# A change to a kernel

A Trainium2 kernel in raw Bass. Each change is traced through the code before it is run; then its result is given, and at the end why.

## The inputs

From the reference program:

~~~python
kernel_name = 'mk_prb_d2_jaxref_r8_9a049a'
~~~

The reference program's inputs, by name, type and shape:

~~~text
L0_attn_u: float32 [2, 2048, 128]
L0_attn_w_in: float32 [384, 128]
L0_attn_b_in: float32 [384]
L0_attn_conv_w: float32 [384, 3]
L0_attn_conv_b: float32 [384]
L0_attn_w1: float32 [64, 33]
L0_attn_b1: float32 [64]
L0_attn_w2: float32 [256, 64]
L0_attn_b2: float32 [256]
L0_attn_filt_bias: float32 [2, 128]
L0_attn_filt_decay: float32 [2, 128]
L0_attn_w_out: float32 [128, 128]
L0_attn_b_out: float32 [128]
L0_ffn_router_w: float32 [128, 8]
L0_ffn_router_bias: float32 []
L0_ffn_gate_w: float32 [8, 128, 64]
L0_ffn_up_w: float32 [8, 128, 64]
L0_ffn_down_w: float32 [8, 64, 128]
L0_ffn_s_gate_w: float32 [128, 256]
L0_ffn_s_up_w: float32 [128, 256]
L0_ffn_s_down_w: float32 [256, 128]
L1_attn_wq: float32 [128, 128]
L1_attn_bq: float32 [128]
L1_attn_wk: float32 [128, 128]
L1_attn_bk: float32 [128]
L1_attn_wv: float32 [128, 128]
L1_attn_bv: float32 [128]
L1_attn_wo: float32 [128, 128]
L1_attn_bo: float32 [128]
L1_ffn_W_A: float32 [8, 64, 128]
L1_ffn_W_B: float32 [8, 256, 64]
L1_ffn_W_up: float32 [8, 256, 128]
L1_ffn_W_down: float32 [8, 128, 256]
~~~

## The kernel

This version passes the check below. Parts that the changes do not touch are left out, as marked.

~~~python
import math
import numpy as np
import concourse.bass as bass
from concourse import mybir
from contextlib import ExitStack
F32 = mybir.dt.float32
F32R = mybir.dt.float32r
I32 = mybir.dt.int32
ALU = mybir.AluOpType
ACT = mybir.ActivationFunctionType
AX = mybir.AxisListType
P = 128
B, L, D = 2, 2048, 128
NI = L // P
T = B * NI
TOK = B * L
CH = 512
NCH = TOK // CH
TPC = CH // P
# ... lines 20 to 29 left out
E1, R1, F1W = 8, 64, 256
M1 = E1 * F1W // P
PAIRS = E1 // 2
EPS = 1e-5
HALVES = 2
GT = T // HALVES
BT = 2 * TPC
NBT = T // BT
SCAP = T * P
XROWS = 8 * SCAP + 8 * P
NB = (2 * T * P + E1 * (P - 1)) // P
NP = -(-NB // 2)
LISTED = (0, *(2 * ((2 * BT * P * (n + 1) - E1 * (P - 1)) // P // 2) for n in range(NBT - 1)), NB)
OLD_END = LISTED[NBT - 1] // 2 + E1 // 2
YFIRST = NB * P + 8
YROWS = YFIRST + 2 * T * P
RING = 5
RW = D + 2
YBUFS = 9
PER_SLOT = 3
ZPARTS = 12
COMP_AT = (1, 3, 5, 7)
UP_HI_AT, UP_LO_AT = 3, 4
WA_AT, WQKV_AT = 5, 7
WEIGH_AT = (16, 22)
ATT_B, ATT_A = 12, 14
# ... lines 56 to 62 stand in the diff
SCATTER_FROM = (30, 42, 54, 66)
ROWS_FROM = 54
SCATTERS = (3, 3, 2, 2, 3, 3)
COUNT_BANK = (3, 3, 5, 5)
COUNT_AT = (16, 16, 17, 16)
ARENA_WORDS = 53000
ARENA_AT = 16640
Z_AT = 10
TURNS_BEFORE = {2: (2,), 4: (3,), 6: (4,), 7: (5,), 8: (6,), 9: (7,)}
ALL_ON_ACT = 2
TURNED_BY = 9
BIAS_IN, BIASES_IN = 7, 13
RT_STEPS = (22, 23, 24, 25, 26, 27, 28, 29)
MAGIC = 12582912.0
PI2_HI = 6.28125
PI2_LO = 2 * math.pi - PI2_HI
PI_IN = 3.1415925
def hyena_moe_program(nc, x, w_inT, conv_rows, peT, w1T, b1, w2b, fdec, fbias, w_outT, b_out,
                      rout_w, rout_b, gate0, up0, down0, wqkv, bkv, bq, wo, bo, w_a, w_at, w_b, w_up, w_dn,
                      dft_f, dft_i, turn_f, turn_i, negt, ident, before, heads, edges,
                      tri, ones, steps, places, spare, out):
    wexp = nc.dram_tensor("expert_weights", (T, 8, P), F32, kind="Internal").ap()
    xnt_dram = [nc.dram_tensor(f"normed_{part}", (P, TOK), F32, kind="Internal").ap() for part in ("hi", "lo")]
    xrows = nc.dram_tensor("expert_rows", (XROWS, RW), F32, kind="Internal").ap()
    yrows = nc.dram_tensor("result_rows", (YROWS, D), F32, kind="Internal").ap()
    ctx = ExitStack()
    with ctx:
        words = [0]
        arena = nc.alloc_sbuf_tensor_at("arena", [P, ARENA_WORDS], F32, offset=ARENA_AT)
        def region(n):
            at = words[0]
            words[0] += -(-n // 8) * 8
            assert words[0] <= ARENA_WORDS, words[0]
            return at
# ... lines 97 to 144 left out
        X = view(rX, T, D)
# ... lines 146 to 155 left out
        ZT = view(rY, 2, CH)
# ... lines 157 to 159 left out
        YT = view(rF + 4096, CH), view(rH + 8192, CH)
# ... lines 161 to 194 left out
        VT = view(rY + 3072, 2, CH)
# ... lines 196 to 198 left out
        YG = view(rA, GT, 2, D)
# ... lines 200 to 203 left out
        ATT = view(l0 + 2048, 2, CH)
        QPS = view(rV, NCH, CH)
        ATTT = view(rY + 3072, 2, CH)
# ... lines 207 to 212 left out
        GE, GT1 = view(rY, BT, 8, 8), view(rY + 512, BT, 8, 8)
# ... lines 214 to 216 left out
        TOPS, RNK1 = view(rY + 1280, 2, T), view(rY + 1344, BT, 8)
        FIRST, SECOND = view(rY + 1408, T, 8), view(rY + 1664, T, 8)
        PAD = view(rY + 1920, 4, 4 + BT, 8)
        POS = view(rY + 2304, BT, 8)
        TMP1 = view(rY + 2368, GT, 8)
        W1ST, W2ND = view(rY + 2496, T), view(rY + 2528, T)
# ... lines 223 to 254 left out
        XT0H, XT0L = split_view("normed_chunk", rW + 512, 2, CH)
        WB0 = view(rW + 2560, M0, CH)
        SG0 = view(rG + 2 * TOK - CH, CH)
        AM0 = view(l0 + 3336, CH), view(rI + 2560, CH)
        assert l0 + 3336 + CH <= rY
        DN_FLAT = view(rW + 512, E1 * 2 * P)
        QEX = view(rI + 3072, 2, CH)
        XRB = view(rI + 4096, RING, 2, RW)
        AMT = view(rI + 4096 + RING * 2 * RW, 2, 4, P)
        YB = view(rW + 2560, YBUFS, 2, D)
        KTHF = view(rW + 2560 + YBUFS * 2 * D, RING, 2)
        DEST = view(rW + 2560 + YBUFS * 2 * D + 16, NP, 2).bitcast(I32)
        assert 2560 + YBUFS * 2 * D + 16 + 2 * NP <= 5120 and 2 * RING <= 16
# ... lines 268 to 271 left out
        BANKS = [ctx.enter_context(nc.psum_tensor(f"banks{n}", [P, 2 * CH], F32)) for n in range(4)]
        PS = [BANKS[n // 2][:, CH * (n % 2):CH * (n % 2 + 1)] for n in range(8)]
# ... lines 274 to 382 left out
        rows_out = [sem(f"rows_out_{bt}") for bt in range(NBT)]
# ... lines 384 to 395 left out
        st_rows = [sem(f"st_rows_{n}") for n in range(YBUFS)]
        dest_in = sem("dest_in")
        ld_back = [sem(f"ld_back_{n}") for n in range(GT // TPC)]
        combined = sem("combined")
# ... lines 400 to 409 left out
        y_sum = sem("y_sum")
# ... lines 411 to 431 left out
        def due(s, at):
            c, rest = divmod(s - at, N0)
            return c - 1 if rest == 0 and 0 <= c - 1 < NCH else None
        def odd_due(s, at):
            c = due(s, at)
            return c // 2 if c is not None and c % 2 else None
# ... lines 438 to 446 left out
        def query_due(s, later):
            last = due(s, LAST_QUERY_AT + later)
            c = due(s, QUERY_AT + later)
# ... lines 450 to 452 left out
        def turn_of(n):
            return ATT_ORDER.index(n)
# ... lines 455 to 462 left out
        def rows_stored(i):
            return 16 * sum(blocks(n) for n in range(i % YBUFS, i + 1, YBUFS))
        def last_use(end, n):
            return end - 1 - (end - 1 - n) % YBUFS
        def shares():
            rows, results, of_slot = 2 * BT * 2, 0, {}
            for slot in range(ROWS_FROM, SLOTS):
                known = 2 * BT * (3 if slot < SCATTER_FROM[3] else 4)
                n = min(PER_SLOT, known - rows)
                made = sum(blocks(i) for i in range(min(max(slot - PAIR0 - 1, 0), NP)))
                late = sum(blocks(i) for i in range(min(max(slot - PAIR0 - YBUFS - 1, 0), NP)))
                m = max(min(PER_SLOT - n, made - results), late - results, 0)
                if slot >= PAIR0 + NP:
# ... lines 476 to 483 left out
        def _(sp):
            sp.dma_start(IDENT, ident).then_inc(ld_ident, 16)
            for n in range(4):
                sp.dma_start(X[:, 8 * n:8 * n + 8, :], x[:, 8 * n:8 * n + 8, :]).then_inc(ld_x[n], 16)
# ... lines 488 to 499 left out
            for to, part in zip(xnt_dram, (XNTH, XNTL)):
                sp.dma_start(to, part.bitcast(F32)).then_inc(st_xnt, 16)
# ... lines 502 to 528 left out
            def load_chunk(c):
                for to, part in zip((XT0H, XT0L), xnt_dram):
                    sp.dma_start(to[:, c % 2, :].bitcast(F32), part[:, CH * c:CH * (c + 1)]).then_inc(ld_xnt[c % 2], 16)
# ... lines 532 to 534 left out
                    sp.dma_start(WB0[64 * e2:64 * e2 + 64, m, :].rearrange("p (t a) -> p t a", a=P),
                                 src.partition_broadcast(64)).then_inc(ld_wexp0[m], 16)
            load_chunk(0)
            load_chunk(1)
            sp.wait_ge(split_hi, 2)
            sp.wait_ge(split_lo, 2)
            sp.wait_ge(w_in, 2 * NJ)
            for m in range(M0):
                load_weights(0, m)
            sp.wait_ge(s3_mm, 2 * NI)
            sp.dma_start(DW0, down0).then_inc(ld_w0, 16)
            for c in range(1, NCH):
                for m in range(M0):
                    sp.wait_ge(weighted, M0 * (c - 1) + m + 1)
                    load_weights(c, m)
                if c + 1 < NCH:
                    sp.wait_ge(u_mm, N0 * c)
                    load_chunk(c + 1)
            sp.wait_ge(u_mm, N0 * NCH)
            sp.dma_start(DN_FLAT, w_dn).then_inc(ld_dn, 16)
            def load_rows(i):
                if opens_stage(i):
                    sp.wait_ge(table_in, stage_of(i) + 1)
                    sp.wait_ge(rows_out[stage_of(i)], 16 * 2 * BT)
                if i >= RING:
                    sp.wait_ge(xt_mm, i - RING + 1)
                    sp.wait_ge(dest_in, i - RING + 1)
# ... lines 562 to 584 stand in the diff
            sp.wait_ge(st_out, 16 * NCH)
        @block.gpsimd
        def _(pool):
            done = [0]
            def link(ins):
                done[0] += 1
                ins.then_inc(pool_chain, 1)
                pool.wait_ge(pool_chain, done[0])
            def root(n):
                pool.wait_ge(ln_var, n + 1)
                if n == 0:
                    pool.wait_ge(fill_set, 2)
                rs = RSTD[:, 8 * n:8 * n + 8]
                nc.gpsimd.tensor_tensor(out=rs, in0=rs, in1=HALF[:, 0, :], op=ALU.pow).then_inc(ln_rstd, 1)
            pool.wait_ge(ld_res, 32)
            for d in range(3):
                pool.wait_ge(spread_in, d + 1)
                nc.gpsimd.tensor_tensor(out=tap(WRES, d), in0=WIN, in1=CWB[:, d, :], op=ALU.mult).then_inc(pool_chain, 1)
                done[0] += 1
            root(0)
            pool.wait_ge(wres_hi, 1)
            nc.gpsimd.tensor_tensor(out=WRESL, in0=WRES, in1=WRESH.bitcast(F32), op=ALU.subtract).then_inc(wres_lo, 1)
            root(1)
            bias = RBIAS[:, 0, :]
            link(nc.gpsimd.tensor_tensor(out=bias, in0=CWB[:, 0, :], in1=CWB[:, 1, :], op=ALU.add))
            link(nc.gpsimd.tensor_tensor(out=bias, in0=bias, in1=CWB[:, 2, :], op=ALU.add))
# ... lines 611 to 628 left out
            for n in range(NCH):
                ins = nc.gpsimd.tensor_tensor(out=X[:, TPC * n:TPC * (n + 1), :], in0=X[:, TPC * n:TPC * (n + 1), :],
# ... lines 631 to 647 left out
            for n, (whole, hi, lo) in enumerate(((GW0, GWH0, GWL0), (UW0, UWH0, UWL0))):
# ... lines 649 to 660 left out
            def scatter(n):
                for i in range(sent[0], min(sent[0] + n, 2 * T)):
                    t, k = divmod(i, 2)
                    if t % BT == 0 and k == 0:
                        pool.wait_ge(slot_in, t // BT + 1)
                    if i == 0:
                        pool.wait_ge(xrows_zero, 16 * ZPARTS)
                    pool.indirect_dma_start(
                        out=xrows, out_offset=bass.IndirectOffsetOnAxis(ap=SLOT[:, k, t:t + 1], axis=0),
                        in_=XNF[:, t, :], in_offset=None).then_inc(rows_out[t // BT], 16)
                sent[0] = max(sent[0], min(sent[0] + n, 2 * T))
            placed = [(i, n) for i in range(NP) for n in range(blocks(i))]
            share = shares()
            stored = [0]
            def results(m):
                for i, n in placed[stored[0]:stored[0] + m]:
# ... lines 677 to 679 left out
                    pool.indirect_dma_start(
                        out=yrows, out_offset=bass.IndirectOffsetOnAxis(ap=DEST[:, i, n:n + 1], axis=0),
                        in_=YB[:, i % YBUFS, n, :], in_offset=None).then_inc(st_rows[i % YBUFS], 16)
                stored[0] += m
            for slot in range(SLOTS):
                c = due(slot, 2)
                if c is not None:
# ... lines 687 to 705 left out
                c = due(slot, 5)
                if c is not None:
                    pool.wait_ge(ln1_xn, c + 1)
                    xs = X[:, TPC * c:TPC * (c + 1), :]
                    nc.gpsimd.tensor_tensor(out=xs, in0=xs, in1=BO.unsqueeze(1).broadcast_to((P, TPC, D)),
                                            op=ALU.add).then_inc(bo_in, 1)
                bt = odd_due(slot, 16)
                if bt is not None:
                    pool.wait_ge(tops_in, bt + 1)
                    tops = TOPS[:, :, BT * bt:BT * (bt + 1)]
                    nc.gpsimd.tensor_tensor(out=tops, in0=tops,
                                            in1=HALF[:, 1, 0:1].unsqueeze(1).broadcast_to((P, 2, BT)),
                                            op=ALU.pow).then_inc(root_in, 1)
                for first in SCATTER_FROM[0:2]:
# ... lines 720 to 725 left out
        def _(act):
# ... lines 727 to 729 left out
            def normalise0(j):
                act.wait_ge(ln_nmr, j // 2 + 1)
                for t in range(TPC * j, TPC * (j + 1)):
                    ins = nc.scalar.activation(XN[:, t, :], X[:, t, :], ACT.Identity, scale=RSTD[:, t:t + 1],
                                               bias=NMR[:, t:t + 1])
                ins.then_inc(ln_xn[1], 1)
            def transposed_hi(j):
                act.wait_ge(lnt_done, j + 1)
                nc.scalar.activation(XNTH[:, CH * j:CH * (j + 1)], PS[4 + j % 4][:, :], ACT.Copy)\
                  .then_inc(xnt_hi, 1)
            for n, to in enumerate((CWB[:, 0, :], CWB[:, 1, :], CWB[:, 2, :], BINB, CBB)):
# ... lines 741 to 802 left out
            for n, (whole, hi) in enumerate(((GW0, GWH0), (UW0, UWH0))):
# ... lines 804 to 820 left out
            def normalise1(j):
# ... lines 822 to 824 left out
                for t in range(TPC * j, TPC * (j + 1)):
                    ins = nc.scalar.activation(XNF[:, t, 0:D], X[:, t, :], ACT.Identity, scale=RSTD[:, t:t + 1],
# ... lines 827 to 862 left out
            def attention_copy(n):
                at = turn_of(n)
# ... lines 865 to 877 left out
            for slot in range(SLOTS):
                st, m = divmod(slot, N0)
                i = slot - PAIR0
                if 0 <= i + 1 < NP:
# ... lines 882 to 887 left out
                for t in range(TPC):
                    c = due(slot, 8 + t)
                    if c is not None:
                        square(TPC * c + t)
                c = due(slot, 5)
                if c is not None:
                    act.wait_ge(xnt1_mm, c + 1)
                    nc.scalar.activation(XNH[:, CH * c:CH * (c + 1)], PS[6], ACT.Copy).then_inc(xn_hi, 1)
# ... lines 896 to 903 left out
                c = due(slot, 3)
                if c is not None:
                    normalise1(c)
                c = query_due(slot, 1)
                if c is not None:
# ... lines 909 to 912 left out
                if 0 <= i < NP:
                    silu_pair(i)
                if 1 <= i <= NP:
                    turned(i - 1)
                c = due(slot, 13)
                if c is not None:
# ... lines 919 to 925 left out
        def _(dve):
            done = [0]
            def link(ins):
                done[0] += 1
                ins.then_inc(dve_chain, 1)
                dve.wait_ge(dve_chain, done[0])
            def stats(t0, n):
                for t in range(t0, t0 + n):
                    ins = nc.vector.bn_stats(out=STAT[:, t, :], in_=X[:, t, :])
# ... lines 935 to 940 left out
            def normed(t, dst):
                return nc.vector.tensor_scalar(out=dst, in0=X[:, t, :], scalar1=MV[:, t, 0:1],
# ... lines 943 to 954 left out
            def chosen(ge, rnk, k):
                link(nc.vector.tensor_reduce(out=rnk, in_=ge, axis=AX.X, op=ALU.add))
# ... lines 957 to 959 left out
            def normalise(dst, src, red, inv, tiny, n):
                link(nc.vector.tensor_reduce(out=red, in_=src, axis=AX.X, op=ALU.add))
# ... lines 962 to 973 left out
            def transposed_lo(j):
                dve.wait_ge(xnt_hi, j + 1)
                at = slice(CH * j, CH * (j + 1))
# ... lines 977 to 1011 left out
            def router0(n, step):
# ... lines 1013 to 1016 left out
                if step == 0:
                    link(nc.vector.tensor_reduce(out=red, in_=log, axis=AX.X, op=ALU.max))
# ... lines 1019 to 1041 left out
            for t in range(T):
# ... lines 1043 to 1059 left out
                if Z_AT <= t < Z_AT + 4:
                    i = t - Z_AT
                    dve.wait_ge(z_mm, i + 1)
                    nc.vector.tensor_scalar(out=ZF[:, CH * i:CH * (i + 1)], in0=PS[4 + i % 2][0:FH, :],
# ... lines 1064 to 1067 left out
                if Z_AT + 4 <= t < Z_AT + 12:
                    half, step = divmod(t - Z_AT - 4, 4)
                    zf, zn = ZF[:, L // 2 * half:L // 2 * (half + 1)], ZN
# ... lines 1071 to 1104 left out
            def residual(j):
# ... lines 1106 to 1108 left out
                xs = X[:, TPC * j:TPC * (j + 1), :]
# ... lines 1110 to 1122 left out
            def spectrum_products(q):
# ... lines 1124 to 1131 left out
                for part, dst in ((0, T1), (1, T2)):
                    h = H[:, part, first:first + GPB, :].unsqueeze(2).broadcast_to((P, GPB, 2, 4 * NI))
# ... lines 1134 to 1145 left out
            def norm_sum(n):
                dve.wait_ge(sq_in, n + 1)
                nc.vector.tensor_reduce(out=LOG1[:, n, :], in_=SQ1[:, n % 2], axis=AX.X, op=ALU.add).then_inc(log1_in, 1)
            def rank(bt, part):
                ts = slice(BT * bt, BT * (bt + 1))
                scores, first, second = LOG1[:, ts, :], FIRST[:, ts, :], SECOND[:, ts, :]
                if part == 0:
                    dve.wait_ge(log1_in, BT * (bt + 1))
                    rank_ties(scores, GE, BT)
                    return
                if part == 1:
                    rank_larger(scores, GE, GT1, BT)
                    return
                link(nc.vector.tensor_reduce(out=RNK1, in_=GE, axis=AX.X, op=ALU.add))
                nc.vector.tensor_scalar(out=first, in0=RNK1, scalar1=1.0, scalar2=None, op0=ALU.is_lt)
                link(nc.vector.tensor_scalar(out=PAD[:, 0, 4:, :], in0=RNK1, scalar1=2.0, scalar2=None, op0=ALU.is_lt))
                nc.vector.tensor_tensor(out=second, in0=PAD[:, 0, 4:, :], in1=first, op=ALU.subtract)
                for n in range(3):
                    by = 1 << n
                    ins = nc.vector.tensor_tensor(out=PAD[:, n + 1, 4:, :], in0=PAD[:, n, 4:, :],
                                                  in1=PAD[:, n, 4 - by:4 + BT - by, :], op=ALU.add)
                    if n < 2:
                        link(ins)
                ins.then_inc(count_in, 1)
                nc.vector.tensor_reduce(out=TOPS[:, 0, ts], in_=scores, axis=AX.X, op=ALU.max)
                link(nc.vector.tensor_tensor(out=POS, in0=scores, in1=second, op=ALU.mult))
                nc.vector.tensor_reduce(out=TOPS[:, 1, ts], in_=POS, axis=AX.X, op=ALU.add).then_inc(tops_in, 1)
            def slots(bt):
                ts = slice(BT * bt, BT * (bt + 1))
                if bt == 0:
                    link(nc.vector.tensor_copy(CARRY, FIRST_ROW[:, 0:8]))
                dve.wait_ge(count_mm, bt + 1)
                link(nc.vector.tensor_tensor(out=BASE, in0=PS[COUNT_BANK[bt]][:, 0:8], in1=CARRY, op=ALU.add))
                nc.vector.tensor_tensor(out=CARRY, in0=PS[COUNT_BANK[bt]][:, 8:16], in1=CARRY, op=ALU.add)
                link(nc.vector.tensor_tensor(out=POS, in0=PAD[:, 3, 3:3 + BT, :],
                                             in1=BASE.unsqueeze(1).broadcast_to((P, BT, 8)), op=ALU.add))
                for k, chosen_one in enumerate((FIRST, SECOND)):
                    link(nc.vector.tensor_tensor(out=TMP1[:, 0:BT, :], in0=POS, in1=chosen_one[:, ts, :], op=ALU.mult))
                    link(nc.vector.tensor_reduce(out=SLOTF[:, k, ts], in_=TMP1[:, 0:BT, :], axis=AX.X, op=ALU.add))
                link(nc.vector.tensor_tensor(out=TMP1[:, 0:BT, :], in0=FIRST[:, ts, :],
                                             in1=STEP[:, 0:8].unsqueeze(1).broadcast_to((P, BT, 8)), op=ALU.mult))
                nc.vector.tensor_reduce(out=XNF[:, ts, D + 1], in_=TMP1[:, 0:BT, :], axis=AX.X, op=ALU.add)
                nc.vector.tensor_copy(XNF[:, ts, D], PLACE[:, ts])
                nc.vector.tensor_copy(SLOT[:, :, ts], SLOTF[:, :, ts]).then_inc(slot_in, 1)
            def tables(k, part):
# ... lines 1191 to 1199 left out
                if part == 0:
                    link(nc.vector.tensor_tensor(out=COUNT, in0=CARRY, in1=FIRST_ROW[:, 0:8], op=ALU.subtract))
                    in_blocks(end2, -(P - 1) / 2 if k < NBT - 1 else (P - 1) / 2)
                    if k == 1:
                        in_blocks(CEIL1, (P - 1) / 2)
                    if k < 2:
                        link(nc.vector.tensor_copy(end1, end2))
                    elif k == 2:
                        link(nc.vector.tensor_tensor(out=end1, in0=end2, in1=CEIL1, op=ALU.min))
                    else:
                        link(nc.vector.tensor_tensor(out=end1, in0=used, in1=CEIL1, op=ALU.max))
                    link(nc.vector.tensor_tensor(out=PADE[:, 0, 8:24], in0=ENDS[:, 8:24], in1=ENDS[:, 0:16],
                                                 op=ALU.subtract))
                    for step in range(4):
                        by = 1 << step
                        link(nc.vector.tensor_tensor(out=PADE[:, step + 1, 8:24], in0=PADE[:, step, 8:24],
                                                     in1=PADE[:, step, 8 - by:24 - by], op=ALU.add))
                if part == 1:
                    link(nc.vector.tensor_tensor(out=START_ROW, in0=ENDS[:, 0:16], in1=ahead, op=ALU.subtract))
                    link(nc.vector.scalar_tensor_tensor(out=START_ROW, in0=START_ROW, scalar=float(P), in1=FIRST_ROW,
                                                        op0=ALU.mult, op1=ALU.add))
                    link(nc.vector.tensor_tensor(out=ROW_STEP[:, 0:15], in0=START_ROW[:, 1:16], in1=START_ROW[:, 0:15],
                                                 op=ALU.subtract))
                    link(nc.vector.tensor_tensor(out=FLAG[:, 0:n], in0=NUMBER[:, 0:n].unsqueeze(2).broadcast_to((P, n, 16)),
                                                 in1=upto.unsqueeze(1).broadcast_to((P, n, 16)), op=ALU.is_ge))
                    link(nc.vector.tensor_tensor(out=STEPPED[:, 0:n], in0=FLAG[:, 0:n],
                                                 in1=EXPERT_STEP.unsqueeze(1).broadcast_to((P, n, 16)), op=ALU.mult))
                    link(nc.vector.tensor_reduce(out=BLOCK_EF[:, listed], in_=STEPPED[:, 0:n], axis=AX.X, op=ALU.add))
                    nc.vector.tensor_copy(BLOCK_E[:, listed], BLOCK_EF[:, listed])
                if part == 2:
                    link(nc.vector.tensor_tensor(out=STEPPED[:, 0:n], in0=FLAG[:, 0:n],
                                                 in1=ROW_STEP.unsqueeze(1).broadcast_to((P, n, 16)), op=ALU.mult))
                    link(nc.vector.tensor_reduce(out=BLOCK_ROWF[:, 0:n], in_=STEPPED[:, 0:n], axis=AX.X, op=ALU.add))
                    link(nc.vector.scalar_tensor_tensor(out=BLOCK_ROWF[:, 0:n], in0=NUMBER[:, 0:n], scalar=float(P),
                                                        in1=BLOCK_ROWF[:, 0:n], op0=ALU.mult, op1=ALU.add))
                    link(nc.vector.tensor_scalar(out=BLOCK_ROWF[:, 0:n], in0=BLOCK_ROWF[:, 0:n],
                                                 scalar1=START_ROW[:, 0:1], scalar2=None, op0=ALU.add))
                    nc.vector.tensor_copy(BLOCK_ROW[:, listed], BLOCK_ROWF[:, 0:n]).then_inc(table_in, 1)
                    if k == NBT - 1:
                        return
                    link(nc.vector.tensor_scalar(out=TAKEN, in0=ahead, scalar1=-1.0, scalar2=float(n), op0=ALU.mult,
                                                 op1=ALU.add))
                    link(nc.vector.tensor_scalar(out=TAKEN, in0=TAKEN, scalar1=0.0, scalar2=None, op0=ALU.max))
                    link(nc.vector.tensor_tensor(out=TAKEN, in0=TAKEN, in1=PADE[:, 0, 8:24], op=ALU.min))
                    link(nc.vector.tensor_tensor(out=used, in0=used, in1=TAKEN[:, 0:8], op=ALU.add))
                    link(nc.vector.tensor_tensor(out=used, in0=used, in1=TAKEN[:, 8:16], op=ALU.add))
            nc.vector.memset(PAD[:, :, :, :], 0.0)
            link(nc.vector.memset(LISTS, 0.0))
            def key_bias(j):
                dve.wait_ge(kv_mm, j + 1)
                if j == 0:
                    dve.wait_ge(pool_set, 3)
                if j >= 3:
                    dve.wait_ge(kvs_mm, 2 * (j - 2))
                nc.vector.tensor_tensor(out=KVS[:, j % 3, :, 0:2 * P], in0=PS[4].rearrange("p (s c) -> p s c", s=2),
                                        in1=BKV.unsqueeze(1).broadcast_to((P, 2, 2 * P)), op=ALU.add)\
                  .then_inc(kv_bias, 1)
            def normed_lo(c):
                dve.wait_ge(xn_hi, c + 1)
                at = slice(CH * c, CH * (c + 1))
                nc.vector.tensor_tensor(out=XNL[:, at], in0=PS[6], in1=XNH[:, at].bitcast(F32),
                                        op=ALU.subtract).then_inc(xn_lo, 1)
# ... lines 1262 to 1271 left out
                nc.vector.tensor_scalar(out=KVK[:, b, P:144], in0=HEADS[:, 0:P:8], scalar1=KSC[:, b, :], scalar2=None,
                                        op0=ALU.mult).then_inc(kv_mask, 1)
            def rows_lo(i):
                dve.wait_ge(xt_hi, i + 1)
                n = P * blocks(i)
                nc.vector.tensor_tensor(out=XTL[:, i % 2, 0:n], in0=PS[0][:, 0:n], in1=XTH[:, i % 2, 0:n].bitcast(F32),
                                        op=ALU.subtract).then_inc(xt_lo, 1)
            def product(i):
                dve.wait_ge(silu1, i + 1)
                if i >= 2:
                    dve.wait_ge(amt_mm, i - 1)
                n = blocks(i)
                nc.vector.tensor_tensor(out=AM1[:, i % 2, 0:n], in0=pair_banks(i)[:, 0:n, F1W:2 * F1W],
                                        in1=SG1[:, i % 2, 0:n], op=ALU.mult).then_inc(mult1, 1)
            def places_of(i):
                n = blocks(i)
                dve.wait_ge(ld_rows[i % RING], rows_loaded(i))
                kth = KTHF[:, i % RING, 0:n]
                link(nc.vector.tensor_tensor(out=kth, in0=XRB[:, i % RING, 0:n, D + 1],
                                             in1=BLOCK_EF[:, 2 * i:2 * i + n], op=ALU.is_equal))
                link(nc.vector.tensor_tensor(out=kth, in0=XRB[:, i % RING, 0:n, D], in1=kth, op=ALU.add))
                nc.vector.tensor_tensor(out=DEST[:, i, 0:n], in0=kth, in1=SPARE[:, 2 * i:2 * i + n], op=ALU.max)\
                  .then_inc(dest_in, 1)
            def result_rows(i):
                dve.wait_ge(down1_mm, i + 1)
                if i >= YBUFS:
                    dve.wait_ge(st_rows[i % YBUFS], rows_stored(i - YBUFS))
# ... lines 1299 to 1312 stand in the diff
                if step < 2:
                    dve.wait_ge(nd_mm, 2 * at + step + 1)
                    nd = o[:, 0:288].rearrange("p (t c) -> p t c", t=2)
                    link(nc.vector.tensor_scalar(out=DEN, in0=nd[:, :, P:144], scalar1=1e-6, scalar2=None, op0=ALU.add))
                    link(nc.vector.reciprocal(DEN, DEN))
                    to = ATT[:, half, 2 * P * step:2 * P * (step + 1)]
                    nc.vector.tensor_tensor(out=to.rearrange("p (t h e) -> p t h e", t=2, h=16),
                                            in0=nd[:, :, 0:P].rearrange("p t (h e) -> p t h e", h=16),
                                            in1=DEN.unsqueeze(3).broadcast_to((P, 2, 16, 8)), op=ALU.mult)\
                      .then_inc(att_in, 1)
                elif step == 3:
                    dve.wait_ge(wo_mm, at + 1)
                    xs = X[:, TPC * n:TPC * (n + 1), :]
                    if n == 0:
                        dve.wait_ge(bo_in, NCH)
                    nc.vector.tensor_tensor(out=xs, in0=o.rearrange("p (t d) -> p t d", d=D), in1=xs, op=ALU.add)\
                      .then_inc(y_sum, 1)
            def query_features(c):
                dve.wait_ge(q_exp, c + 1)
                dve.wait_ge(q_pos, c + 1)
                q = QPS[:, c, :]
                nc.vector.tensor_tensor(out=q, in0=q, in1=QEX[:, c % 2, :], op=ALU.add).then_inc(q_fm, 1)
            def weigh(step):
                if step == 0:
                    dve.wait_ge(root_in, NBT)
                    nc.vector.tensor_tensor(out=EXP2, in0=TOPS[:, 1, :], in1=TOPS[:, 0, :], op=ALU.subtract)\
                      .then_inc(rt_sub, 1)
                else:
                    dve.wait_ge(rt_exp, 3)
                    link(nc.vector.tensor_scalar(out=SUM2, in0=EXP2, scalar1=1.0, scalar2=None, op0=ALU.add))
                    link(nc.vector.reciprocal(W1ST, SUM2))
                    link(nc.vector.tensor_tensor(out=W2ND, in0=W1ST, in1=EXP2, op=ALU.mult))
            for slot in range(SLOTS):
                i = slot - PAIR0
                if 0 <= i + 1 < NP:
                    rows_lo(i + 1)
                c = due(slot, 1)
                if c is not None:
                    residual(c)
                for h in range(2):
                    c = due(slot, 9 + 3 * h)
                    if c is not None:
                        key_bias(2 * c + h)
                c = due(slot, 17)
                if c is not None and (c + 1) % (NCH // B) == 0:
                    mask_sums(c // (NCH // B))
                c = due(slot, 3)
                if c is not None:
                    negated_mean(c)
                c = due(slot, 6)
                if c is not None:
                    normed_lo(c)
                if i >= 0:
                    for n, step in attention_steps(i - 1):
                        attention_step(n, step)
                if 0 <= i < NP:
                    product(i)
                    places_of(i)
                if 2 <= i < NP + 2:
                    result_rows(i - 2)
                c = due(slot, 14)
                if c is not None:
                    query_features(c)
                for bt, at in enumerate(COUNT_AT):
                    if odd_due(slot, at + 1) == bt:
                        slots(bt)
                if slot < N0 * NCH:
                    product0(slot)
                if slot - 1 in COMP_AT:
                    weights_lo(COMP_AT.index(slot - 1))
                for t in range(TPC):
                    c = due(slot, 9 + t)
                    if c is not None:
                        norm_sum(TPC * c + t)
                for part, at in enumerate((12, 14, 15)):
                    bt = odd_due(slot, at)
                    if bt is not None:
                        rank(bt, part)
                for part in range(3):
                    bt = odd_due(slot, 19 + part)
                    if bt is not None:
                        tables(bt, part)
# ... lines 1395 to 1406 stand in the diff
            def router0_back(n):
                pe.wait_ge(rt_w, n + 1)
                nc.tensor.transpose(PS[0][:, 0:P], WGT, IDENT).then_inc(rt_tr, 1)
            def split_product(o, left, right, start=True, stop=True):
                (lh, ll), (rh, rl) = left, right
                mm(o, lh, rh, start=start, stop=False, skip_group_check=True)
                mm(o, lh, rl, start=False, stop=False, skip_group_check=True)
                return mm(o, ll, rh, start=False, stop=stop, skip_group_check=True)
            def project(n):
                t = ORDER[n]
                b = t // NI
                pe.wait_ge(xnt_lo, min(t + 1, T - 1) // TPC + 1)
                if n == NI - 2:
                    pe.wait_ge(edge_set, 1)
                if n >= 4:
                    pe.wait_ge(res_out, n - 3)
                for d in (1, 0, 2):
                    if d == 0 and t % NI == 0:
                        xt = (SHIFTH[:, 2 * b, :], SHIFTL[:, 2 * b, :])
                    elif d == 2 and t % NI == NI - 1:
                        xt = (SHIFTH[:, 2 * b + 1, :], SHIFTL[:, 2 * b + 1, :])
                    else:
                        xt = [part[:, P * (t + d - 1):P * (t + d)] for part in (XNTH, XNTL)]
                    m = OD + E0 if d == 1 else OD
                    ins = split_product(PS[n % 4][:, 0:m], xt, (tap(WRESH, d, m), tap(WRESL, d, m)),
                                        start=(d == 1), stop=(d == 2))
# ... lines 1433 to 1450 left out
            for t in range(T):
# ... lines 1452 to 1454 left out
                if Z_AT - 1 <= t < Z_AT + 3:
# ... lines 1456 to 1461 left out
                    mm(PS[4 + i % 2][0:FH, :], W1S, PET[:, CH * i:CH * (i + 1)], start=True, stop=True)\
# ... lines 1463 to 1575 left out
            def gate0(n):
                ck, m = divmod(n, N0)
# ... lines 1578 to 1582 left out
                if m == 0:
                    pe.wait_ge(ld_xnt[ck % 2], 32 * (ck // 2 + 1))
                split_product(PS[0], (GWH0[:, m, :], GWL0[:, m, :]),
                              (XT0H[:, ck % 2, :], XT0L[:, ck % 2, :])).then_inc(g_mm, 1)
            def up0_step(n):
                ck, m = divmod(n, N0)
# ... lines 1589 to 1593 left out
                split_product(PS[1], (UWH0[:, m, :], UWL0[:, m, :]),
                              (XT0H[:, ck % 2, :], XT0L[:, ck % 2, :])).then_inc(u_mm, 1)
            def down0_step(n):
                ck, m = divmod(n, N0)
                if n == 0:
                    pe.wait_ge(ld_w0, 48)
                if m < M0:
                    pe.wait_ge(weighted, M0 * ck + m + 1)
# ... lines 1602 to 1649 left out
            def queries(c):
                if c == NCH - 1:
                    pe.wait_ge(sq_in, T)
                split_product(query_bank(c), (WQKVH[:, 0:P], WQKVL[:, 0:P]),
                              (XNH[:, CH * c:CH * (c + 1)], XNL[:, CH * c:CH * (c + 1)])).then_inc(q_mm, 1)
            def expert_gates(n):
                if n:
                    pe.wait_ge(sq_in, n)
                else:
                    pe.wait_ge(split_lo, 3)
                if n == T - TPC:
                    pe.wait_ge(slot_in, 3)
                tok = slice(P * n, P * (n + 1))
                split_product(PS[5], (XNH[:, tok], XNL[:, tok]), (WAH[:, :, :], WAL[:, :, :])).then_inc(gh_mm, 1)
            def counts(bt):
                pe.wait_ge(count_in, bt + 1)
                pe.wait_ge(vt_in, min(2 * bt + 4, NCH))
                if bt == 2:
                    pe.wait_ge(sq_in, T - TPC)
                if bt == 3:
                    pe.wait_ge(q_pos, NCH)
                o = PS[COUNT_BANK[bt]]
                mm(o[:, 0:8], TRI, PAD[:, 3, 3 + BT, :], start=True, stop=True)
                mm(o[:, 8:16], ONES, PAD[:, 3, 3 + BT, :], start=True, stop=True).then_inc(count_mm, 1)
# ... lines 1674 to 1738 left out
            def attention_step(n, step):
                at, half, o = turn_of(n), n // (NCH // B), attention_bank(n)
                if step == 0:
                    pe.wait_ge(q_fm, n + 1)
                    pe.wait_ge(kv_mask, n // (NCH // B) + 1)
                    if n % (NCH // B):
                        pe.wait_ge(y_sum, turn_of(n - 1) + 1)
# ... lines 1746 to 1756 left out
                elif step == 2:
                    pe.wait_ge(att_in, 2 * at + 2)
                    for t in range(TPC):
                        ins = nc.tensor.transpose(o[:, P * t:P * (t + 1)], ATT[:, half, P * t:P * (t + 1)], IDENT)
                    ins.then_inc(att_mm, 1)
                else:
                    pe.wait_ge(attt_in, at + 1)
                    for t in range(TPC):
                        ins = mm(o[:, D * t:D * (t + 1)], ATTT[:, half, P * t:P * (t + 1)], WO,
                                 start=True, stop=True)
                    ins.then_inc(wo_mm, 1)
            for slot in range(SLOTS):
                st, m = divmod(slot, N0)
                i = slot - PAIR0
                if st < NCH:
                    gate0(slot)
                if 0 <= i + 1 < NP:
                    turn_rows(i + 1)
                if 0 <= i < NP:
                    gate_up(i)
                if 0 <= i + 2 < NP:
                    fetch(i + 2)
                for t, at in enumerate((7, 8, 10, 11)):
                    c = due(slot, at)
                    if c is not None:
                        keys_values(TPC * c + t)
                if m == 0 and st < NCH:
                    turn_values(st)
                if slot in COMP_AT:
                    gate_weights(COMP_AT.index(slot))
                if st < NCH:
                    up0_step(slot)
                if m == 1 and st < NCH:
                    output(st)
                c = due(slot, 4)
                if c is not None:
                    turn_normed(c)
                for t in range(TPC):
                    c = due(slot, 7 + t)
                    if c is not None:
                        expert_gates(TPC * c + t)
                for h in range(2):
                    c = due(slot, 15 + h)
                    if c is not None:
                        key_value_sum(2 * c + h)
                c = query_due(slot, 0)
                if c is not None:
                    queries(c)
                for bt, at in enumerate(COUNT_AT):
                    if odd_due(slot, at) == bt:
                        counts(bt)
                if 1 <= i <= NP:
                    turn_products(i - 1)
                if 1 <= slot <= N0 * NCH:
                    down0_step(slot - 1)
                if 2 <= i < NP + 2:
                    down_rows(i - 2)
                for n, step in attention_steps(i):
                    attention_step(n, step)
_OUT = ((P, T, D), "float32")
def _constants():
    f32 = np.float32
    a, k2, i = np.arange(P), np.arange(P), np.arange(NI)
    th = 2 * np.pi * ((4 * k2 + 1)[None, None, :] * (NI * a[:, None, None] + i[None, :, None]) % ROTATION) / ROTATION
    mf = np.stack([np.cos(th), -np.sin(th)], axis=2)
    mi = mf.transpose(3, 1, 2, 0) / L / L
    th = 2 * np.pi * (np.outer(i, i) % NI) / NI
    turns = np.array([[np.cos(th), -np.sin(th)], [np.sin(th), np.cos(th)]])
    fw = np.einsum("rsiq,xc->rixsqc", turns, np.eye(4)).reshape(P, P)
    t = np.linspace(0.0, 1.0, L).astype(f32)
    bands = np.linspace(0.0, EMB - 1.0, EMB).astype(f32)
    pe = np.sin((t[:, None] * bands[None, :]).astype(f32) * f32(10.0)).astype(f32)
    ch = np.arange(D)
    edges = np.zeros((P, 2))
    edges[0, 0] = edges[P - 1, 1] = 1
    before = np.broadcast_to((np.arange(8)[None, :] < np.arange(8)[:, None]), (P, 8, 8))
    tables = {
        "dft_f": mf, "dft_i": mi, "turn_f": fw, "turn_i": fw.T,
        "negt": -t.reshape(P, NI), "ident": np.eye(P), "before": before, "heads": (ch[:, None] // 8 == ch[None, :] // 8),
        "tri": np.triu(np.ones((P, P)), 1), "ones": np.ones((P, P)),
        "spare": 1 + np.arange(P)[:, None] + P * np.arange(72)[None, :],
        "places": YFIRST + 2 * (np.arange(P)[:, None] + P * np.arange(T)[None, :]),
        "steps": np.concatenate([np.arange(32), SCAP * np.arange(8), SCAP * np.arange(8), [1] * 7, [1 - E1], [1] * 7, [0]]),
        "edges": edges, "peT": pe.reshape(P, NI, EMB).transpose(2, 1, 0).reshape(EMB, L),
    }
    return {k: np.ascontiguousarray(v, dtype=f32) for k, v in tables.items()}
def kernel(**inputs):
    import concourse.bacc as _bacc
    from concourse.bass_utils import run_bass_kernel_spmd as _run
# ... lines 1846 to 1882 left out
~~~

## The check

Each version is built for the chip and then run in the instruction-level simulator with its race detector on. The run must end, and the outputs must be finite and agree with the reference within bounds. A version can fail by a data race, a semaphore race, a deadlock, NaN or inf, wrong values, a read of memory that it has not written, or a refusal by the build. The simulator fills memory that was never written with NaN and refuses most reads of bytes that still belong to an earlier tile. The race detector takes semaphore waits and drains, with what follows from them, as order. Queue order serves between TensorE's matmuls and transposes, except in the row-tile case below; on another engine it does not order a compute instruction's write after an earlier compute instruction's read, whatever the distance. It also counts as data races, when nothing orders them, two engines on one PSUM bank and 32-partition quadrant, reads included; two matmuls from different row tiles of one tiling mode into one bank and quadrant; and two Pool instructions in which different Q7 cores both read or both write the same 16 partitions, the cores being counted from each operand's start partition. A wait on an engine's compute instruction covers its earlier compute instructions. Most reads of SBUF or PSUM bytes last written under another tensor's name are refused, padding included.

## Change 1, to the kernel above

~~~diff
--- before.py
+++ after.py
@@ -56,7 +56,8 @@
 ATT_STEPS, ATT_PERIOD = 4, 6
 QUERY_AT, LAST_QUERY_AT = 7, 12
 ATT_ORDER = (0, 4, 1, 5, 2, 6, 3, 7)
-BACK_AT, BACK_STEP = 31, 2
+BACK_AT, BACK_STEP = 29, 3
+OLD_TILES = BT * (NBT - 1)
 W_PARTS = 4
 PAIR0 = 52
 SLOTS = PAIR0 + NP + 2
@@ -562,23 +563,23 @@
                 for n in range(blocks(i)):
                     row = sp.value_load(BLOCK_ROW[0:1, 2 * i + n:2 * i + n + 1], min_val=0, max_val=XROWS - P)
                     sp.dma_start(XRB[:, i % RING, n, :], xrows[bass.ds(row, P), :]).then_inc(ld_rows[i % RING], 16)
-            def load_results(half):
-                for n in range(YBUFS):
-                    sp.wait_ge(st_rows[n], rows_stored(last_use((OLD_END, NP)[half], n)))
-                if half == 0:
+            def load_results(c):
+                if c in (0, OLD_TILES // TPC):
+                    for n in range(YBUFS):
+                        sp.wait_ge(st_rows[n], rows_stored(last_use(NP if c else OLD_END, n)))
+                if c == 0:
                     for bt in range(NBT):
                         sp.wait_ge(rows_out[bt], 16 * 2 * BT)
-                for ck in range(GT // TPC):
-                    if half:
-                        sp.wait_ge(combined, TPC * (ck + 1))
-                    at = YFIRST + 2 * CH * (GT // TPC * half + ck)
-                    sp.dma_start(YG[:, TPC * ck:TPC * (ck + 1)],
-                                 yrows[at:at + 2 * CH, :].rearrange("(t p k) d -> p t k d", p=P, k=2))\
-                      .then_inc(ld_back[ck], 16)
+                if c >= GT // TPC:
+                    sp.wait_ge(combined, TPC * (c - GT // TPC + 1))
+                at, n = YFIRST + 2 * CH * c, c % (GT // TPC)
+                sp.dma_start(YG[:, TPC * n:TPC * (n + 1)],
+                             yrows[at:at + 2 * CH, :].rearrange("(t p k) d -> p t k d", p=P, k=2))\
+                  .then_inc(ld_back[n], 16)
             for i in range(NP):
                 load_rows(i)
-            load_results(0)
-            load_results(1)
+            for c in range(NCH):
+                load_results(c)
             for ck in range(NCH):
                 sp.wait_ge(combined, TPC * (ck + 1))
                 sp.dma_start(out[:, TPC * ck:TPC * (ck + 1), :], X[:, TPC * ck:TPC * (ck + 1), :]).then_inc(st_out, 16)
@@ -1299,14 +1300,15 @@
                 n = blocks(i)
                 nc.vector.tensor_copy(YB[:, i % YBUFS, 0:n, :], PS[6][:, 0:P * n].rearrange("p (s d) -> p s d", d=D))\
                   .then_inc(y_in1, 1)
-            def combine(g, t):
-                dve.wait_ge(ld_back[t // TPC], 16 * (g + 1))
-                x = X[:, GT * g + t, :]
+            def combine(t):
+                at = t % GT
+                dve.wait_ge(ld_back[at // TPC], 16 * (t // GT + 1))
+                x = X[:, t, :]
                 if t % TPC == 0:
-                    dve.wait_ge(y_sum, turn_of((GT * g + t) // TPC) + 1)
-                link(nc.vector.scalar_tensor_tensor(out=x, in0=YG[:, t, 1, :], scalar=W1ST[:, GT * g + t:GT * g + t + 1],
+                    dve.wait_ge(y_sum, turn_of(t // TPC) + 1)
+                link(nc.vector.scalar_tensor_tensor(out=x, in0=YG[:, at, 1, :], scalar=W1ST[:, t:t + 1],
                                                     in1=x, op0=ALU.mult, op1=ALU.add))
-                nc.vector.scalar_tensor_tensor(out=x, in0=YG[:, t, 0, :], scalar=W2ND[:, GT * g + t:GT * g + t + 1],
+                nc.vector.scalar_tensor_tensor(out=x, in0=YG[:, at, 0, :], scalar=W2ND[:, t:t + 1],
                                                in1=x, op0=ALU.mult, op1=ALU.add).then_inc(combined, 1)
             def attention_step(n, step):
                 at, half, o = turn_of(n), n // (NCH // B), attention_bank(n)
@@ -1395,12 +1397,10 @@
                 if i in WEIGH_AT:
                     weigh(WEIGH_AT.index(i))
                 if i >= BACK_AT:
-                    for t in range(BACK_STEP * (i - BACK_AT), min(BACK_STEP * (i - BACK_AT + 1), GT)):
-                        combine(0, t)
-            for t in range(min(BACK_STEP * (NP + 2 - BACK_AT), GT), GT):
-                combine(0, t)
-            for t in range(GT):
-                combine(1, t)
+                    for t in range(BACK_STEP * (i - BACK_AT), min(BACK_STEP * (i - BACK_AT + 1), OLD_TILES)):
+                        combine(t)
+            for t in range(min(BACK_STEP * (NP + 2 - BACK_AT), OLD_TILES), T):
+                combine(t)
         @block.tensor
         def _(pe):
             mm = nc.tensor.matmul
~~~

### Trace

1. The diff, in order.
 - Constants: `BACK_AT, BACK_STEP` go from 31, 2 to 29, 3; new `OLD_TILES = BT * (NBT - 1)`.
 - SP queue: `load_results` takes a chunk `c` instead of a half. It touches `st_rows`, `rows_out`, `combined`, `ld_back`, YG and `yrows`.
 - VectorE `combine` takes a global tile `t`, with `at = t % GT`. It touches X, YG, W1ST, W2ND, `ld_back`, `y_sum` and `combined`.
 - VectorE slot loop: from `i >= BACK_AT` it combines up to OLD_TILES instead of GT; the tail runs on to T.

2. Numbers. T = 32, NCH = 8, TPC = 4, GT = 16, BT = 8, NBT = 4, so OLD_TILES = 24. NB = (8192 + 1016)//128 = 71 and NP = 36. LISTED = (0, 8, 24, 40, 71), so OLD_END = 40//2 + 4 = 24. RING = 5, PAIR0 = 52, SLOTS = 90, so `i` ends at 37.

3. Indices of the new loads. For c = 0, `at` is YFIRST and n = 0. For c = 3, n = 3. For c = 4, n = 0 and `at = YFIRST + 4096`. For c = 7, n = 3 and `at = YFIRST + 7168`, ending at YFIRST + 8192 = YROWS. Each chunk spans 1024 rows, that is 4 tiles × 128 × 2. The old formula `YFIRST + 2 * CH * (4 * half + ck)` gives the same addresses, so this part is in bounds.

4. `ld_back` counts. Chunk n adds 16 and chunk n + 4 adds 16. `combine(t)` waits for `16 * (t // GT + 1)`: 16 for t = 0..15 and 32 for t = 16..31. The second load into a YG slot waits `combined` ≥ 4(c − 4 + 1), that is 4 for c = 4, after tiles 0..3 are combined. Two increments of one `ld_back[n]` are therefore never in flight together. Overwriting YG is ordered behind its VectorE readers.

5. Combine coverage. At i = 29, t = 0, 1, 2; at i = 30, t = 3, 4, 5; at i = 36, t = 21, 22, 23; at i = 37 the range is empty. The tail starts at min(3·9, 24) = 24 and runs to 31. Each tile occurs once, in ascending order, which the `combined` thresholds for the stores need.

6. Is the wait at the first moved combine reachable? At i = 29 the VectorE queue ends the slot with `combine(0)`, which opens with `dve.wait_ge(ld_back[at // TPC], 16 * (t // GT + 1))`, here `ld_back[0]` ≥ 16. The only printed increment is in `load_results(0)` on SP. SP's program is `for i in range(NP): load_rows(i)` first and `load_results` after it, so `load_rows(35)` has to pass before `load_results(0)` is issued.

7. What `load_rows(35)` needs: `sp.wait_ge(xt_mm, i - RING + 1)` and `sp.wait_ge(dest_in, i - RING + 1)`, both with 35 − 5 + 1 = 31. `dest_in` is incremented once per `places_of(i)` by `.then_inc(dest_in, 1)`. VectorE calls that under `if 0 <= i < NP`, earlier in the same slot than the combine.

8. Counting on VectorE. Once slot i = 29 has run its `places_of(29)`, the pairs 0..29 have given 30 increments. The 31st comes from `places_of(30)`, which stands in slot i = 30, behind `combine(0)` on the same in-order queue. `load_rows(34)` needs 30 and gets it; `load_rows(35)` needs 31 and does not.

9. The cycle. VectorE at i = 29 waits for `ld_back[0]`. That needs SP to pass `load_rows(35)`, which needs `dest_in` = 31, and that needs VectorE to pass the wait. Could another line raise `dest_in`? The printed code has only the one in `places_of`. Could `ld_back[0]` already hold 16 from something earlier? Only `load_results` increments it in the printed lines. The `i` in `if i >= BACK_AT` is `slot - PAIR0`, set at the head of the loop; no printed line between rebinds it, and the helpers have their own locals.

10. Check against the first version. BACK_AT = 31: after `places_of(31)` the count is 32, at least 31, so SP passes `load_rows(35)` and goes on to `load_results(0)`. The remaining waits there, `st_rows` for pairs below 24 and `rows_out`, depend on nothing after i = 31 on VectorE. A start of 30 would give exactly 31. A start of 29 falls one short, whatever the timing.

11. Second place: chunks 4 and 5. `if c in (0, OLD_TILES // TPC)` waits on `st_rows` at c = 0 (pairs 0..23) and c = 6 (all 36). Chunks 4 and 5 hold tiles 16..23 and add only `combined`. Are those rows all stored by pair 23? `CEIL1` is taken at `k == 1`, when CARRY covers batches 0 and 1, that is tiles 0..15. The last stage uses `end1 = max(used, CEIL1)`, so only blocks holding rows of tiles 0..15 are brought forward. Blocks of tiles 16..23 can stand after block 48, with their scatters still pending. Reading `yrows` there would be unordered with the Pool scatter. The Trainium skill's DMA page says that only the full completion semaphore shows that data has landed, so this would be a data race or stale values.

12. Legality and memory: the combine operands keep their shapes, no buffer grows, and no PSUM bank is newly touched. Nothing here concerns the build's space.

13. Weighing. The fault of step 11 needs chunk 4's load to be issued, and that load stands behind `load_rows(35)`, which never passes. The cycle of step 9 is certain on every schedule and comes first: SP stalls at pair 35 and VectorE at slot i = 29, and the other queues run dry behind them. The forecast is a hang.

Verdict before the run: it deadlocks (chance of passing: 2 in 100).

### Result

The version deadlocked.

~~~text
DeadlockException: Deadlock detected!
simulate(): machine quiescent with 9 timeline(s) still parked — deadlock:
  Core 0: DVE waits for SP, SP waits for DVE.
  Core 0: DVE is stuck at I-5423 (EventSemaphore, just before kernel.py:1309): ld_back_0 (Sem240) is 0 and must be >= 16. SP I-1345 (DMACopy, kernel.py:576) would add 16, but comes 11 instructions after I-1319, where SP is stuck; 1 more instruction would add to it.
  Core 0: SP is stuck at I-1319 (TensorLoad, kernel.py:564): dest_in (Sem239) is 30 and must be >= 31. DVE I-5447 (TensorTensor, kernel.py:1294) would add 1, but comes 13 instructions after I-5423, where DVE is stuck; 5 more instructions would add to it.
  Core 0: ACT is stuck at I-3453 (EventSemaphore, just before kernel.py:850): xt_mm (Sem220) is 32 and must be >= 33. PE I-11331 (Matmult, kernel.py:1698) would add 1, but comes 1 instruction after I-11330, where PE is stuck; 3 more instructions would add to it.
  Core 0: PL is stuck at I-2149 (RegisterMove, just before kernel.py:681): y_in1 (Sem229) is 28 and must be >= 29. DVE I-5450 (TensorCopy, kernel.py:1301) would add 1, but comes 15 instructions after I-5423, where DVE is stuck; 7 more instructions would add to it.
  Core 0: PE is stuck at I-11330 (Matmult, kernel.py:1698): xt_lo (Sem222) is 31 and must be >= 32. DVE I-5436 (TensorTensor, kernel.py:1278) would add 1, but comes 7 instructions after I-5423, where DVE is stuck; 4 more instructions would add to it.
~~~

## Trying a fix

Steps 8 and 9 found the cycle: DVE waits on `ld_back_0` (0, needs 16), SP on `dest_in` (30, needs 31). A start of 30 supplies it. Step 11's slip needs `CEIL1` taken over 24 tiles and `OLD_END` covering their at most 55 blocks, 28 pairs.

~~~diff
--- before.py
+++ after.py
@@ -41,5 +41,5 @@
 NP = -(-NB // 2)
 LISTED = (0, *(2 * ((2 * BT * P * (n + 1) - E1 * (P - 1)) // P // 2) for n in range(NBT - 1)), NB)
-OLD_END = LISTED[NBT - 1] // 2 + E1 // 2
+OLD_END = -(-((2 * BT * (NBT - 1) * P + E1 * (P - 1)) // P) // 2)
 YFIRST = NB * P + 8
 YROWS = YFIRST + 2 * T * P
@@ -57,5 +57,5 @@
 QUERY_AT, LAST_QUERY_AT = 7, 12
 ATT_ORDER = (0, 4, 1, 5, 2, 6, 3, 7)
-BACK_AT, BACK_STEP = 29, 3
+BACK_AT, BACK_STEP = 30, 3
 OLD_TILES = BT * (NBT - 1)
 W_PARTS = 4
@@ -1202,5 +1202,5 @@
                     link(nc.vector.tensor_tensor(out=COUNT, in0=CARRY, in1=FIRST_ROW[:, 0:8], op=ALU.subtract))
                     in_blocks(end2, -(P - 1) / 2 if k < NBT - 1 else (P - 1) / 2)
-                    if k == 1:
+                    if k == 2:
                         in_blocks(CEIL1, (P - 1) / 2)
                     if k < 2:
~~~

At i = 30 `dest_in` reaches 31 and `y_in1` 29 before the combine, so SP can pass and pairs below 28 can be stored. At stage 2 the minimum becomes `end2`; the last stage then lists all blocks of tiles 0..23 first. The main risk is tile 12 at i = 34: its `y_sum` count of 7 likely arrives from the attention step earlier in that slot, but that schedule is left out. Left-out uses of `OLD_END` are a smaller risk. Chance of passing: 82 in 100.

The patched version passed the check.

The run confirms that a start of 30 breaks the cycle (the patched version was not run on a chip). The patch cures the fault and gives up one slot of the earlier start; three tiles per slot and `OLD_TILES` stay. The `CEIL1` and `OLD_END` hunks were never tested alone, so step 11's fault is not proven. They lean on the left-out `in_blocks`, and the forecast's `y_sum` timing is a guess at left-out lines.

## Why change 1 failed

The deciding rule comes from the code and the message: a wait cannot be met by an increment that depends on work queued behind that wait. Before the change, the later start in `BACK_AT, BACK_STEP = 31, 2` kept `combine(0, 0)` behind the `places_of` calls that SP's last `load_rows` counts. A chip would hang too; the Trainium skill's page on debugging hangs lists unsatisfiable semaphore waits as a cause.

The trace in hindsight. Steps 6 to 9 decided it, and the message confirms them. Step 6 is loose: `load_results(4)` also adds to `ld_back[0]`, the message's "1 more instruction", but it stands later on the same SP queue, so the cycle holds. Step 10's count for a start of 30 is borne out by the patched version, which passed with it.

Step 11's second fault, chunks 4 and 5 read before all their rows are stored, was never run alone: the deadlock came first, and the patch changes the lines for both together. It agrees with the printed `CEIL1` lines but leans on `in_blocks`, which is left out. The kernel before the change lacks it: its early load takes only tiles 0 to 15, and `load_results(1)` waits for the stores of all 36 pairs.

To carry over. When a consumer's wait is moved earlier on an in-order queue, count what the producer's queue must pass before the awaited load, and check that the moved wait does not stand ahead of one of those increments.
